# A change to a kernel

A Trainium2 kernel in raw Bass. Each change is traced through the code before it is run; then its result is given, and at the end why.

## The inputs

The reference program's inputs, by name, type and shape:

~~~text
x: float32 [6250, 256]
src: int32 [200000]
dst: int32 [200000]
L0_gnn_W: float32 [512, 256]
L0_gnn_b: float32 [256]
L0_mix_W_qkv: float32 [256, 768]
L0_mix_b_qkv: float32 [768]
L0_mix_W_out: float32 [256, 256]
L0_mix_b_out: float32 [256]
L0_ffn_router_w: float32 [8, 256]
L0_ffn_w1: float32 [8, 682, 256]
L0_ffn_w2: float32 [8, 256, 682]
L0_ffn_w3: float32 [8, 682, 256]
~~~

## The kernel

This version passes the check below. Parts that the changes do not touch are left out, as marked.

~~~python
import concourse.bass as bass
from concourse import mybir
from contextlib import ExitStack
P = 128
F32 = mybir.dt.float32
F16 = mybir.dt.float16
I32 = mybir.dt.int32
U32 = mybir.dt.uint32
ALU = mybir.AluOpType
ACT = mybir.ActivationFunctionType
AX = mybir.AxisListType
RMAX = bass.bass_isa.ReduceOp.max
NODES = 6250
C = 256
KC = C // P
TILES = -(-NODES // P)
NPAD = TILES * P
LAST = NODES - (TILES - 1) * P
EDGES = 200000
ET = -(-EDGES // P)
# ... lines 21 to 26 left out
EXP = 8
HID = 682
FULL = HID // P
HT_FULL = EXP * FULL
REST = HID - FULL * P
HT = HT_FULL + -(-EXP * REST // P)
HPAD = HT * P
MAIN = FULL * P
BT = 4
NB = BT * P
NODE_GROUPS = -(-TILES // BT)
FULL_GROUPS = TILES // BT
# ... lines 39 to 42 left out
TROW = 64
# ... lines 44 to 46 left out
REGION = -(-NODES // P) * P + P
BLOCKS = (2 * NODES + EXP * (P - 1)) // P
SPARE = BLOCKS - -(-2 * NODES // P)
XROWS = EXP * REGION + SPARE * P
XROW = 544
GATES_AT, ID_AT = 2 * C, 2 * C + 2 * EXP
# ... lines 53 to 55 left out
WEXP = W1W3 + 2 * KT * C
CHUNKS = 2 * KC * EXP // 2 + EXP + 1
STORED = 1
RING = 4
# ... lines 60 to 66 left out
PAIRS = P // 2
# ... lines 68 to 70 left out
OH = 8
GI = PAIRS // OH
# ... lines 73 to 76 left out
STEPS = BT * GI
def some(n):
    return not (isinstance(n, int) and n == 0)
# ... lines 80 to 92 left out
def chunk_count(c):
# ... lines 94 to 101 stand in the diff
            return ctx.enter_context(nc.semaphore(name))
# ... lines 103 to 107 left out
        XT = dram("xn_cols", (NPAD, C))
        XD = dram("routed", (XROWS, XROW // 2), I32)
        ACC = dram("summed", (NPAD + P, C))
        WD = dram("w_split", (EXP * P, WEXP), F16)
# ... lines 112 to 117 left out
        wexp = at("wexp", [P, EXP, WEXP], F16, 0)
# ... lines 119 to 134 left out
        GROUP = EXP * 2 * WEXP
        xt = at("xt", [P, 2, BT, C], F32, GROUP)
        xnt = at("xnt", [P, 2, BT, C], F32, GROUP + 8192)
# ... lines 138 to 142 left out
        xrow = at("xrow", [P, 2, BT, XROW], F16, GROUP + 40960)
# ... lines 144 to 156 left out
        sig = at("sig", [P, HID], F32, GROUP + 16384)
# ... lines 158 to 162 left out
        FIXED = GROUP + 50688
# ... lines 164 to 173 left out
        before = at("before", [P, P], F32, FIXED + 14144)
        ones = at("ones", [P, P], F32, FIXED + 14656)
        padrow = at("padrow", [P, XROW], F16, FIXED + 15168)
        lane = at("lane", [P, P], F16, FIXED + 16256)
        SMALL = FIXED + 16512
# ... lines 179 to 182 left out
        base = at("base", [P, TILES], F32, SMALL + 864)
        nodeid = at("nodeid", [P, BT * NODE_GROUPS], I32, SMALL + 1088)
        tab = at("tab", [P, 3, TROW], I32, SMALL + 1312)
# ... lines 186 to 188 left out
        edst = at("edst", [P, 1], I32, SMALL + 3424)
        edf = at("edf", [P, 1], F32, SMALL + 3456)
# ... lines 191 to 193 left out
        one = at("one", [P, 1], F32, SMALL + 4416)
        wmx = at("wmx", [P, 3 * LOADS], F32, SMALL + 4448)
        st = at("st", [P, 64], F32, SMALL + 4544)
# ... lines 197 to 199 left out
        held = at("held", [P, 8], F32, SMALL + 8992)
        spread = at("spread", [P, P], F32, SMALL + 9024)
        tops = at("tops", [P, P], F32, SMALL + 9536)
        offs8 = at("offs8", [P, EXP], F32, SMALL + 4832)
# ... lines 204 to 209 left out
        mask = at("mask", [P, BT, EXP], F32, SMALL + 5760)
        tally = at("tally", [P, BT, EXP], F32, SMALL + 5888)
        total = at("total", [P, EXP], F32, SMALL + 6016)
# ... lines 213 to 220 left out
        padi = at("padi", [P, EXP], I32, SMALL + 7904)
# ... lines 222 to 241 left out
        rng = rng_t[:, :]
        drow = drow_t[:, :, :]
# ... lines 244 to 249 stand in the diff
        PR = PQ[1]
# ... lines 251 to 264 left out
        s_tile = sems("s_tile", 2)
# ... lines 266 to 269 left out
        s_wl = sems("s_wl", EXP)
        s_x1st = sems("s_x1st", 2)
        s_scat = sems("s_scat", 2)
        s_fill = sem("s_fill")
# ... lines 274 to 304 left out
        s_mix = sem("s_mix")
# ... lines 306 to 308 left out
        s_ready = sem("s_ready")
# ... lines 310 to 320 left out
        s_agg = sem("s_agg")
        s_nei = sem("s_nei")
# ... lines 323 to 327 left out
        s_query_psum = sem("s_query_psum")
        s_neigh_psum = sem("s_neigh_psum")
        s_query = sem("s_query")
        s_neigh_t = sem("s_neigh_t")
        s_square = sem("s_square")
        s_query_norm = sem("s_query_norm")
        s_graph_psum = sem("s_graph_psum")
        s_value_psum = sem("s_value_psum")
        s_value = sem("s_value")
        s_square_psum = sem("s_square_psum")
        s_square_t = sem("s_square_t")
        s_graph = sem("s_graph")
        s_graph_norm = sem("s_graph_norm")
        s_attn_psum = sem("s_attn_psum")
        s_x1 = sem("s_x1")
        s_stat = sem("s_stat")
        s_norm2 = sem("s_norm2")
        s_norm2_psum = sem("s_norm2_psum")
# ... lines 346 to 349 left out
        s_exp = sem("s_exp")
# ... lines 351 to 356 stand in the diff
        s_h = sems("s_h", 2)
# ... lines 358 to 367 left out
        ds = bass.ds
        def halves_of(n):
            return [(j, range(2 * j, min(2 * j + 2, n))) for j in range((n + 1) // 2)]
        def rows_of(t, first, n):
            return t[ds(first * P, n * P), :].rearrange("(t p) c -> p t c", p=P)
# ... lines 373 to 397 left out
        def key_tiles(r):
            half, which = divmod(r - 2, 2)
            tiles = ((mine_a, mine_b), (late_a, late_b))[half][which]
# ... lines 401 to 414 stand in the diff
            with engine.Fori(1, BLOCKS // RING) as turn:
                for k in range(RING):
# ... lines 417 to 420 left out
        def _(sp):
# ... lines 422 to 452 left out
            def step(s, k, sizes):
                if n := sizes[0]:
                    sp.wait_ge(s_lnl, s + 1)
                    sp.dma_start(rows_of(XH, BT * s, n), xhb[k % 2][:, 0:n, :]).then_inc(s_xst[k % 2], 16)
                    sp.dma_start(xres[:, BT * s:BT * s + n, 0:2 * C], xhb[k % 2][:, 0:n, :]).then_inc(s_xst[k % 2], 16)
                    sp.wait_ge(s_lnc, s + 1)
                    sp.dma_start(rows_of(XT, BT * s, n), xtb[k % 2][:, 0:n, :]).then_inc(s_xst[k % 2], 16)
                for c in (2 * s + 4, 2 * s + 5):
                    if c < 3 * LOADS:
                        load_weights(c)
                if sizes[2] and s >= 2:
                    load_group(s + 2, (k + 2) % BT)
                if s == 3:
                    sp.wait_ge(s_mark, 1)
                    sp.dma_start(MARK, mark[:, :]).then_inc(s_mst, 16)
                if s == 4:
                    sp.wait_ge(s_comb, 1)
                    sp.dma_start(comb[0:P - 1, EJ * P:EJ * P + P], comb[1:P, 0:P]).then_inc(s_halo, 16)
                    sp.wait_ge(s_halo, 16)
                    to = EDGES_AT.rearrange("(p i) e -> p i e", i=PER)
                    windows = bass.AP(comb[:, :].tensor, comb[:, :].offset, [[EJ * P + P, P], [EDGE, PER], [1, P]])
                    for i in range(0, PER, PER // 4):
                        sp.dma_start(to[:, i:i + PER // 4, :], windows[:, i:i + PER // 4, :]).then_inc(s_est, 16)
            first_pass(step)
# ... lines 477 to 489 stand in the diff
                if c < 2 * KC * EXP // 2:
                    n, k = divmod(c, KC * EXP // 2)
                    first = (k // (EXP // 2)) * HPAD
# ... lines 493 to 505 left out
            def store_split(c):
# ... lines 507 to 519 left out
                else:
                    for h, part in enumerate(split(c)):
                        first = last_weight(h, FULL)
# ... lines 523 to 538 left out
            sp.wait_ge(s_wst[0], 16 * (CHUNKS // 2 + 2))
            sp.wait_ge(s_wst[1], 16 * (CHUNKS // 2))
            for e in range(STORED + 1):
                sp.dma_start(wexp[:, e, :], WD[e * P:(e + 1) * P, :]).then_inc(s_wl[e], 16)
            def node_group(g, par, sums):
# ... lines 544 to 564 stand in the diff
            for i in range(RING):
                load_block(i, i)
            for e in range(STORED + 1, EXP):
                sp.wait_ge(s_wl[e], 16)
                sp.sem_inc(s_ready, 1)
# ... lines 570 to 574 left out
            for i in range(BLOCKS - BLOCKS % RING - RING, BLOCKS - RING):
                sp.wait_ge(s_acc, 16 * i + 16)
# ... lines 577 to 583 stand in the diff
            for g in range(3):
                load_sums(g)
            for g in range(NODE_GROUPS):
# ... lines 587 to 589 left out
                for c in range(KC):
                    sp.wait_ge(s_outs[c], g + 1)
                    sp.sem_inc(s_sp, 1)
                    sp.dma_start(outT[c * P:(c + 1) * P, NB * g:NB * g + n], outs[:, g % 2, c, 0:n]).then_inc(s_out[g % 2], 16)
# ... lines 594 to 596 left out
        def _(pool):
# ... lines 598 to 630 left out
            def gather_extra(t):
                first = pool.value_load(tab[0:1, 0, ds(t, 1)], min_val=0, max_val=ET - 1)
                n = pool.value_load(tab[0:1, 1, ds(t, 1)], min_val=0, max_val=ET)
                done = pool.value_load(tab[0:1, 2, ds(t, 1)], min_val=0, max_val=ET * TILES)
                with pool.If(n > 0):
                    with pool.Fori(0, n) as i:
                        pool.wait_ge(s_xd, done + i + 1)
                        col = nc.s_assert_within(first + i, 0, ETW - 1,
                                                 skip_runtime_bounds_check_because="the table's counts end at the last edge tile")
                        pool.dma_start(esrc[:, :], srcT[:, ds(col, 1)], allow_slow_non_contiguous=True).then_inc(s_xi, 16)
                        pool.dma_start(edst[:, :], dstT[:, ds(col, 1)], allow_slow_non_contiguous=True).then_inc(s_xi, 16)
                        pool.wait_ge(s_xi, (done + i) * 32 + 32)
                        pool.sem_inc(s_xs, 1)
                        pool.indirect_dma_start(erow[:, 0:2 * C], None, XH,
                                                bass.IndirectOffsetOnAxis(ap=esrc[:, 0:1], axis=0)).then_inc(s_xr, 16)
# ... lines 646 to 653 stand in the diff
# ... lines 654 to 667 left out
            for par in range(2):
                pool.memset(xrow[:, par, :, ID_AT + 2:XROW], 0.0).then_inc(s_const, 1)
# ... lines 670 to 676 left out
# ... lines 677 to 687 stand in the diff
                pool.wait_ge(s_y, i + 1)
                if some(i):
# ... lines 690 to 696 left out
        def _(act):
            def round_out(s, r):
# ... lines 699 to 707 left out
                else:
                    _, keys, first, n = key_tiles(r)
# ... lines 710 to 714 left out
            def adjacency(t, q, i):
                act.wait_ge(s_used, GI * t + i + 3)
                if i == 0 and not (isinstance(t, int) and t < 2):
                    act.wait_ge(s_agg, t - 1)
                for j in range(2):
                    first = 2 * OH * i + OH * j
                    last = act.activation(adj[:, q % 2, :, first:first + OH],
                                          AB[j][:, 0:OH * TILES].rearrange("p (d a) -> p a d", a=TILES), ACT.Copy)
                last.then_inc(s_adj, 1)
# ... lines 724 to 768 left out
            def split_high(c):
                act.wait_ge(s_raw[c % 4], chunk_count(c))
                if c >= 2:
                    act.wait_ge(s_wst[c % 2], 16 * (c // 2))
                if c == CHUNKS - 1:
                    act.wait_ge(s_wst[1], 16 * (CHUNKS // 2))
                n = chunk_weight(c)
                act.activation(split(c)[0], raw(c), ACT.Copy, scale=cst[:, n:n + 1]).then_inc(s_whi, 1)
            act.wait_ge(s_xst[0], 48 * 7)
            act.wait_ge(s_xst[1], 48 * 6)
            for i in range(GI):
# ... lines 780 to 806 stand in the diff
                                act.activation(query[:, b_, :], query[:, b_, :], ACT.Square, accum_out=st[:, b_:b_ + 1])
                            act.drain().then_inc(s_square, 1)
                        if k == 6 + 2 * j:
# ... lines 810 to 820 stand in the diff
                            for m in tiles:
                                act.activation(x2[:, m, :], graph[:, m, :], ACT.Square, accum_out=st[:, 8 + m:9 + m])
                        if k == 22 + j:
# ... lines 824 to 827 left out
                            act.drain().then_inc(s_norm2, 1)
                    if k == 8:
                        act.drain().then_inc(s_query_norm, 1)
                    if k == 11:
# ... lines 832 to 846 stand in the diff
                    act.wait_ge(s_hid[a], i)
                o, m = (0, HALF) if a == 0 else (HALF, HID)
                act.activation(sig[:, o:m], H1[a][:, 0:m - o], ACT.Silu, scale=cst[:, 3:4]).then_inc(s_sig[a], 1)
# ... lines 850 to 866 left out
# ... lines 867 to 873 stand in the diff
                act.activation(outs[:, g % 2, 0, 0:n], bank[2 * (g % 2)][:, 0:n], ACT.Copy).then_inc(s_outs[0], 1)
        @block.tensor
        def _(pe):
# ... lines 877 to 882 left out
            def build(t, i):
                pe.wait_ge(s_hot, GI * t + i + 1)
                if some(t) or i:
                    pe.wait_ge(s_adj, GI * t + i)
                for w in range(OH):
                    last = pe.matmul(AB[w // 4][:, (w % 4) * AD:(w % 4 + 1) * AD], hot[:, i % 2, w // 2, 0:P, w % 2],
                                     hot[:, i % 2, w // 2, P:P + AD, w % 2],
                                     start=True, stop=True)
                last.then_inc(s_used, 1)
            def gather_sum(t, q, i, extra):
                A = AG[q % 2]
# ... lines 894 to 1012 left out
# ... lines 1013 to 1035 stand in the diff
                        pe.wait_ge(s_tile[par], 16 * (g - par) + 32)
                    if k == 2:
                        pe.wait_ge(s_slot, g)
                    if k < min(BT, n):
                        for c in range(KC):
                            last = pe.matmul(PQ[k // 2][:, half(k)], xnt[:, par, k, c * P:(c + 1) * P], wq_s[:, c, :],
# ... lines 1042 to 1048 stand in the diff
                        if k % 2 or k == n - 1:
                            last.then_inc(s_neigh_psum, 1)
# ... lines 1051 to 1058 stand in the diff
                        if m % 2 or m == n - 1:
                            last.then_inc(s_graph_psum, 1)
# ... lines 1061 to 1067 stand in the diff
                        if m % 2 or m == n - 1:
                            last.then_inc(s_value_psum, 1)
# ... lines 1070 to 1076 stand in the diff
                                        last = pe.transpose(PT[j][:, o:o + P], query[:, m, c * P:(c + 1) * P], ident[:, :])
                                last.then_inc(s_square_psum, 1)
# ... lines 1079 to 1086 stand in the diff
                        if m % 2 or m == n - 1:
                            last.then_inc(s_attn_psum, 1)
# ... lines 1089 to 1095 stand in the diff
                                        last = pe.transpose(PT[j][:, o:o + P], x2[:, m, c * P:(c + 1) * P], ident[:, :])
                                last.then_inc(s_norm2_psum, 1)
                    if k == 26:
                        pe.wait_ge(s_norm2_t, g + 1)
                        pe.wait_ge(s_slot, g)
                        for q_ in range(n):
                            for c in range(KC):
                                last = pe.matmul(PR[:, q_ * EXP:(q_ + 1) * EXP], turned[:, q_, c * P:(c + 1) * P], rw_s[:, c, :],
                                                 start=(c == 0), stop=(c == KC - 1))
# ... lines 1105 to 1118 stand in the diff
                pe.wait_ge(s_xb[k % RING], 4 * (i - k % RING) + 16 if not isinstance(i, int) else 16 * (i // RING) + 16)
                if some(i):
# ... lines 1121 to 1124 left out
            def first(i, k, a, e):
# ... lines 1126 to 1143 left out
            def second(i, k, e):
                for a in range(2):
                    pe.wait_ge(s_lo[a], i + 1)
                if some(i):
                    pe.wait_ge(s_y, i)
                for j in range(KT):
                    rows_ = P if j < FULL else REST
                    for n, (h, w) in enumerate(((0, 0), (0, 1), (1, 0))):
                        f = last_weight(w, j)
                        last = pe.matmul(YP[:, 0:C], hh[0:rows_, k % 2, h, j, :],
                                         wexp[0:rows_, ds(e, 1), f:f + C].rearrange("p e j -> p (e j)"),
                                         start=(j == 0 and n == 0), stop=(j == KT - 1 and n == 2))
                last.then_inc(s_yp, 1)
# ... lines 1157 to 1169 stand in the diff
                    turn_input(i + 1, k + 1)
# ... lines 1171 to 1183 stand in the diff
                        pe.wait_ge(s_outs[c], g - 1)
# ... lines 1185 to 1190 left out
        def _(dve):
            def link(_=None):
                dve.drain()
# ... lines 1194 to 1200 left out
            def rsqrt(y, v, t):
# ... lines 1202 to 1204 left out
                    refine(y, v, t)
# ... lines 1206 to 1211 stand in the diff
                dve.tensor_reduce(dmin, drow, AX.X, ALU.min)
# ... lines 1213 to 1218 left out
                dve.drain().then_inc(s_mark, 1)
# ... lines 1220 to 1277 left out
            def greatest(c, m):
                dve.wait_ge(s_w[m], 16 * (c // 4) + 16 if isinstance(c, int) else 4 * (c - m) + 16)
                dve.tensor_reduce(wmx[:, ds(c, 1)], wst[:, m * LCOL:(m + 1) * LCOL], AX.X, ALU.max, apply_absolute_value=True).then_inc(s_wm, 1)
            def centre(weights, cols):
# ... lines 1282 to 1286 left out
                for i, wgt in enumerate(weights):
                    dve.tensor_scalar(wgt, wgt, cols[:, 3 + i:4 + i], None, ALU.subtract)
            def range_table():
# ... lines 1290 to 1297 stand in the diff
                dve.tensor_copy(tab[:, 1, 0:TILES], run[0])
                dve.tensor_copy(rall[:, 0:TILES], run[0])
# ... lines 1300 to 1311 left out
            def step(s, k, sizes):
# ... lines 1313 to 1426 left out
            def weight_scales():
# ... lines 1428 to 1439 left out
                dve.tensor_scalar(cst[:, 5:6], cst[:, 5:6], p[:, 2:3], 2.0 ** -10, ALU.mult, ALU.mult)
# ... lines 1441 to 1447 stand in the diff
                    last = dve.tensor_tensor(hot[:, i % 2, :, o:o + n, :], count[:, None, o:o + n, :].broadcast_to(by_two),
                                             keys_[:, :, None, :].broadcast_to(by_two), ALU.is_equal)
                last.then_inc(s_hot, 1)
            def one_hots_extra(t, extra):
                with dve.If(extra > 0):
                    n = dve.value_load(tab[0:1, 1, ds(t, 1)], min_val=0, max_val=ET)
                    with dve.If(n > 0):
                        done = dve.value_load(tab[0:1, 2, ds(t, 1)], min_val=0, max_val=ET * TILES)
# ... lines 1456 to 1466 stand in the diff
                dve.reciprocal(sc[:, 35:36], sc[:, 34:35])
                link()
                dve.tensor_scalar(neigh[:, par, q, :], A[:, 0:C], sc[:, 35:36], 1.0 / XS, ALU.mult, ALU.mult)\
                    .then_inc(s_nei, 1)
            def split_low(c):
                dve.wait_ge(s_whi, c + 1)
                n = chunk_weight(c)
                high, low = split(c)
                dve.scalar_tensor_tensor(out=low, in0=raw(c), scalar=cst[:, n:n + 1], in1=high,
                                         op0=ALU.mult, op1=ALU.subtract).then_inc(s_wlo, 1)
                if c == CHUNKS - 4:
                    link()
                    dve.memset(wst[:, 0:EXP * C], 0.0).then_inc(s_wz, 1)
# ... lines 1480 to 1485 stand in the diff
            weight_scales()
# ... lines 1487 to 1507 left out
            for k in range(KC):
# ... lines 1509 to 1535 stand in the diff
# ... lines 1536 to 1538 left out
# ... lines 1539 to 1553 stand in the diff
                            for q_ in tiles:
                                dve.scalar_tensor_tensor(out=xt[:, par, q_, :], in0=graph[:, q_, :], scalar=st[:, 32 + q_:33 + q_],
# ... lines 1556 to 1562 stand in the diff
# ... lines 1563 to 1600 left out
                    if k == 21:
# ... lines 1602 to 1606 left out
                        dve.scalar_tensor_tensor(out=st[:, 20:20 + n], in0=mv[:, 0:n, 0], scalar=-1.0, in1=st[:, 16:16 + n],
                                                 op0=ALU.mult, op1=ALU.mult).then_inc(s_stat, 1)
# ... lines 1609 to 1622 stand in the diff
# ... lines 1623 to 1628 left out
                    if k == 29:
# ... lines 1630 to 1639 left out
                        dve.tensor_copy(tally[:, 0, :], total[:, :])
                        for q_ in range(n):
# ... lines 1642 to 1647 stand in the diff
# ... lines 1648 to 1661 left out
                    if k == 31:
# ... lines 1663 to 1669 left out
                        for j in range(2):
# ... lines 1671 to 1685 stand in the diff
# ... lines 1686 to 1739 left out
# ... lines 1740 to 1746 stand in the diff
# ... lines 1747 to 1784 left out
~~~

## The check

Each version is built for the chip and then run in the instruction-level simulator with its race detector on. The run must end, and the outputs must be finite and agree with the reference within bounds. A version can fail by a data race, a semaphore race, a deadlock, NaN or inf, wrong values, a read of memory that it has not written, or a refusal by the build. The simulator fills memory that was never written with NaN and refuses most reads of bytes that still belong to an earlier tile.

## Change 1, to the kernel above

~~~diff
--- before.py
+++ after.py
@@ -94,8 +94,18 @@
     return 16 * sum(chunk_dmas(k) for k in range(c + 1) if k % 4 == c % 4)
 def chunk_weight(c):
     return c // EXP if c < 2 * EXP else 2
+def load_size(g):
+    return min(BT, TILES - BT * g)
 def tiles_in(g):
-    return BT if not isinstance(g, int) else min(BT, TILES - BT * g)
+    return BT if some(g) else TILES - BT * (NODE_GROUPS - 1)
+def first_tile(g):
+    return BT * (g - 1) if some(g) else TILES - 1
+def turn_of(g, q):
+    return BT * g - 3 + q if some(g) else q
+def tile_at(t):
+    return t - 1 if some(t) else TILES - 1
+def halves_before(g):
+    return 2 * g - 1 if some(g) else 0
 def gnn_mix_moe(nc, x, srcT, dstT, dst_rows, Wg, bg, Wq, Wk, WvT, bq, bk, bv, Wo, bo, rwT, wT, outT):
     with ExitStack() as ctx:
         def sem(name):
@@ -244,6 +254,7 @@
         kidx, dmin, dmax = rng[:, 0:EJ], rng[:, 20:20 + EJ], rng[:, 40:40 + EJ]
         ra, rb = by_tile_t[:, 0, :, :], by_tile_t[:, 1, :, :]
         rloc, rall = rng[:, 100:100 + 2 * TILES], rng[:, 200:200 + 2 * TILES]
+        turned_ = rng[:, 440:440 + 2 * TILES]
         run = [rng[:, 300 + 64 * i:300 + 64 * i + TILES] for i in range(2)]
         bank = [ctx.enter_context(nc.psum_tensor(f"bank{i}", [P, 512], F32)) for i in range(8)]
         PQ, PT, AG, AB = bank[0:2], bank[2:4], (bank[5], bank[4]), bank[6:8]
@@ -351,6 +362,7 @@
         s_mask = sem("s_mask")
         s_rank = sem("s_rank")
         s_slot = sem("s_slot")
+        s_pads = sem("s_pads")
         s_blocks = sem("s_blocks")
         s_xtp = sem("s_xtp")
         s_xt = sem("s_xt")
@@ -401,14 +413,15 @@
             return tiles, (key_a, key_b)[which], HALVES[0] * P * half, HALVES[half]
         def first_pass(step):
             for s in range(NODE_GROUPS + 2):
-                step(s, s % BT, {i: tiles_in(s + i) if 0 <= s + i < NODE_GROUPS else 0 for i in range(-2, 3)})
+                step(s, s % BT, {i: load_size(s + i) if 0 <= s + i < NODE_GROUPS else 0 for i in range(-2, 3)})
         def node_groups(engine, body):
-            with engine.Fori(0, (FULL_GROUPS - 2) // 2) as turn:
+            for g in range(2):
+                body(g, g, STEPS)
+            with engine.Fori(0, (NODE_GROUPS - 5) // 2) as turn:
                 for par in range(2):
-                    body(2 * turn + par, par, STEPS)
-            for g in range((FULL_GROUPS - 2) // 2 * 2, NODE_GROUPS):
-                left = TILES - BT * (g + 1)
-                body(g, g % 2, GI * max(0, min(BT, left)))
+                    body(2 * turn + 2 + par, par, STEPS)
+            for g in range(NODE_GROUPS - 3, NODE_GROUPS):
+                body(g, g % 2, STEPS if g < NODE_GROUPS - 1 else 0)
         def blocks(engine, body):
             for k in range(RING):
                 body(k, k)
@@ -477,13 +490,13 @@
             def load_nodes(g, par):
                 n = tiles_in(g)
                 if not isinstance(g, int) or g > 1:
-                    sp.wait_ge(s_norm2, 2 * (g - 1))
+                    sp.wait_ge(s_norm2, halves_before(g - 1))
                     sp.sem_inc(s_sp, 1)
-                    sp.wait_ge(s_value_psum, 2 * (g - 1))
+                    sp.wait_ge(s_value_psum, halves_before(g - 1))
                     sp.sem_inc(s_sp, 1)
                     sp.wait_ge(s_x1st[par], 8 * (g - par))
-                sp.dma_start(xt[:, par, 0:n, :], rows_of(x, BT * g, n)).then_inc(s_tile[par], 16)
-                sp.dma_start(xnt[:, par, 0:n, :], rows_of(XT, BT * g, n)).then_inc(s_tile[par], 16)
+                sp.dma_start(xt[:, par, 0:n, :], rows_of(x, first_tile(g), n)).then_inc(s_tile[par], 16)
+                sp.dma_start(xnt[:, par, 0:n, :], rows_of(XT, first_tile(g), n)).then_inc(s_tile[par], 16)
             def load_raw(c):
                 if c >= 4:
                     sp.wait_ge(s_wlo, c - 3)
@@ -544,21 +557,23 @@
                 n = tiles_in(g)
                 sp.wait_ge(s_x1, g + 1)
                 sp.sem_inc(s_sp, 1)
-                sp.dma_start(rows_of(ACC, BT * g, n), xt[:, par, 0:n, :]).then_inc(s_x1st[par], 16)
+                sp.dma_start(rows_of(ACC, first_tile(g), n), xt[:, par, 0:n, :]).then_inc(s_x1st[par], 16)
                 if not (isinstance(g, int) and g + 2 >= NODE_GROUPS):
                     load_nodes(g + 2, par)
+                if isinstance(g, int) and g == NODE_GROUPS - 2:
+                    sp.wait_ge(s_pads, 1)
+                    for e in range(EXP):
+                        first = sp.value_load(padi[0:1, e:e + 1], min_val=e * REGION, max_val=e * REGION + NODES - NB)
+                        sp.dma_start(XD[ds(first, NB + P), :].rearrange("(k p) c -> p k c", p=P),
+                                     padrow[:, :].bitcast(I32)[:, None, :].broadcast_to((P, BT + 1, XROW // 2))).then_inc(s_fill, 16)
             node_groups(sp, node_group)
-            sp.wait_ge(s_blocks, 1)
-            for e in range(EXP):
-                first = sp.value_load(padi[0:1, e:e + 1], min_val=e * REGION, max_val=e * REGION + NODES)
-                sp.dma_start(XD[ds(first, P), :], padrow[:, :].bitcast(I32)).then_inc(s_fill, 16)
             for e in range(STORED + 1):
                 sp.wait_ge(s_wl[e], 16)
                 sp.sem_inc(s_ready, 1)
             for par in range(2):
                 sp.wait_ge(s_x1st[par], 16 * ((NODE_GROUPS + 1 - par) // 2))
                 sp.wait_ge(s_scat[par], 2 * 16 * sum(tiles_in(g) for g in range(par, NODE_GROUPS, 2)))
-            sp.wait_ge(s_fill, 16 * (SPARE + 1 + EXP))
+            sp.wait_ge(s_blocks, 1)
             def load_block(i, k):
                 first = sp.value_load(rowi[0:1, ds(i, 1)], min_val=0, max_val=XROWS - P)
                 sp.dma_start(xb[:, k, :].bitcast(I32), XD[ds(first, P), :]).then_inc(s_xb[k], 16)
@@ -577,7 +592,7 @@
                 load_block(i + RING, i % RING)
             sp.wait_ge(s_acc, 16 * BLOCKS)
             def load_sums(g):
-                n = tiles_in(g)
+                n = load_size(g)
                 if g >= 4:
                     sp.wait_ge(s_turn, g - 3)
                 sp.dma_start(sums_in[:, g // 2 % 2, g % 2, 0:n, :], rows_of(ACC, BT * g, n)).then_inc(s_sum[g % 4], 16)
@@ -646,8 +661,10 @@
             def scatter(g, par):
                 pool.wait_ge(s_slot, g + 1)
                 pool.sem_inc(s_pool, 1)
+                if isinstance(g, int) and g == NODE_GROUPS - 1:
+                    pool.wait_ge(s_fill, 16 * (SPARE + 1 + EXP))
                 for q in range(tiles_in(g)):
-                    rows_ = LAST if isinstance(g, int) and BT * g + q == TILES - 1 else P
+                    rows_ = P if some(g) else LAST
                     for k in range(2):
                         pool.indirect_dma_start(XD, bass.IndirectOffsetOnAxis(ap=sloti[0:rows_, par, k, q:q + 1], axis=0),
                                                 xrow[0:rows_, par, q, :].bitcast(I32), None).then_inc(s_scat[par], 16)
@@ -677,11 +694,10 @@
             pool.wait_ge(s_xst[0], 48 * 7)
             pool.wait_ge(s_xst[1], 48 * 6)
             pool.wait_ge(s_tab, 1)
-            for t in range(BT):
-                gather_extra(t)
+            gather_extra(0)
             def node_group(g, par, sums):
                 for q in range(sums // GI):
-                    gather_extra(BT * (g + 1) + q)
+                    gather_extra(turn_of(g + 1, q))
                 scatter(g, par)
             node_groups(pool, node_group)
             def block_(i, k):
@@ -780,27 +796,30 @@
                 adjacency(0, 0, i)
             act.wait_ge(s_kx, TILES)
             act.wait_ge(s_cst, 1)
-            for k in range(STEPS):
-                q, i = divmod(k, GI)
-                adjacency(q + 1, q + 1, i)
-                if k < CHUNKS:
-                    split_high(k)
+            for i in range(GI):
+                adjacency(1, 1, i)
             def node_group(g, par, sums):
                 n = tiles_in(g)
                 for k in range(STEPS):
                     q, i = divmod(k, GI)
-                    t = BT * (g + 1) + q + 1
+                    t = turn_of(g + 1, q) + 1
                     if k < sums and not (isinstance(t, int) and t >= TILES):
-                        adjacency(t, q + 1, i)
+                        adjacency(t, q, i)
+                    if not some(g) and k < CHUNKS:
+                        split_high(k)
+                    if k == 0 and isinstance(g, int) and g == NODE_GROUPS - 1:
+                        act.wait_ge(s_agg, TILES)
+                        for e in range(STORED + 1, EXP):
+                            act.dma_start(wexp[:, e, :], WD[e * P:(e + 1) * P, :]).then_inc(s_wl[e], 16)
                     for j, tiles in halves_of(n):
                         both = slice(tiles[0], tiles[-1] + 1)
                         a, b_ = tiles[0], tiles[-1]
                         if k == 2 + 2 * j:
-                            act.wait_ge(s_neigh_psum, 2 * g + j + 1)
+                            act.wait_ge(s_neigh_psum, halves_before(g) + j + 1)
                             act.activation(turned[:, both, :], PT[j][:, 0:len(tiles) * C].rearrange("p (t c) -> p t c", c=C), ACT.Copy)\
                                 .then_inc(s_neigh_t, 1)
                         if k == 4 + 2 * j:
-                            act.wait_ge(s_query, 2 * g + j + 1)
+                            act.wait_ge(s_query, halves_before(g) + j + 1)
                             act.activation(query[:, a, :], query[:, a, :], ACT.Square, accum_out=st[:, a:a + 1])
                         if k == 5 + 2 * j:
                             if b_ > a:
@@ -810,11 +829,11 @@
                             for m in tiles:
                                 act.activation(x2[:, m, :], query[:, m, :], ACT.Square, accum_out=st[:, 4 + m:5 + m])
                         if k == 8 + 2 * j:
-                            act.wait_ge(s_graph, 2 * g + j + 1)
+                            act.wait_ge(s_graph, halves_before(g) + j + 1)
                             act.activation(graph[:, both, :], graph[:, both, :], ACT.Relu)
                             act.drain()
                         if k == 9 + j:
-                            act.wait_ge(s_square_psum, 2 * g + j + 1)
+                            act.wait_ge(s_square_psum, halves_before(g) + j + 1)
                             act.activation(turned[:, both, :], PT[j][:, 0:len(tiles) * C].rearrange("p (t c) -> p t c", c=C), ACT.Copy)\
                                 .then_inc(s_square_t, 1)
                         if k == 9 + 2 * j:
@@ -832,15 +851,14 @@
                         act.drain().then_inc(s_graph_norm, 1)
                     if k == 24:
                         if not isinstance(g, int) or g > 1:
-                            act.wait_ge(s_scat[par], 2 * BT * 8 * (g - par))
+                            act.wait_ge(s_scat[par], 64 * (g - par) - 96 * (1 - par))
                         act.activation(xrow[:, par, 0:n, 0:C], x2[:, 0:n, :], ACT.Copy, scale=XS).then_inc(s_high, 1)
                     if k == 29:
                         act.wait_ge(s_less, g + 1)
                         act.activation(ex[:, 0:n, :], less[:, 0:n, :], ACT.Exp).then_inc(s_exp, 1)
             node_groups(act, node_group)
-            act.wait_ge(s_blocks, 1)
-            for e in range(STORED + 1, EXP):
-                act.dma_start(wexp[:, e, :], WD[e * P:(e + 1) * P, :]).then_inc(s_wl[e], 16)
+            act.activation(sig[:, 0:1], one[:, :], ACT.Silu)
+            act.drain()
             def silu(i, a):
                 act.wait_ge(s_h[a], i + 1)
                 if some(i):
@@ -867,7 +885,7 @@
             blocks(act, block_)
             high(BLOCKS - 1, BLOCKS - 1, 1)
             for g in range(NODE_GROUPS):
-                n = tiles_in(g) * P
+                n = load_size(g) * P
                 act.wait_ge(s_turn, g + 1)
                 if g >= 2:
                     act.wait_ge(s_out[g % 2], 16 * KC * (g // 2))
@@ -1013,23 +1031,21 @@
             pe.wait_ge(s_xst[1], 48 * 6)
             pe.wait_ge(s_tab, 1)
             extra = pe.value_load(tab[0:1, 0, TROW - 1:TROW], min_val=0, max_val=1)
-            for q in range(BT):
-                if q == 1:
-                    pe.wait_ge(s_mix, 1)
-                for i in range(GI):
-                    build(q + 1, i)
-                    gather_sum(q, q, i, extra)
+            for i in range(GI):
+                build(1, i)
+                gather_sum(0, 0, i, extra)
+            pe.wait_ge(s_mix, 1)
             def half(q):
                 return slice((q % 2) * C, (q % 2) * C + C)
             def node_group(g, par, sums):
                 n = tiles_in(g)
                 for k in range(STEPS):
                     q, i = divmod(k, GI)
-                    t = BT * (g + 1) + q
+                    t = turn_of(g + 1, q)
                     if k < sums:
                         if not (isinstance(t, int) and t + 1 >= TILES):
                             build(t + 1, i)
-                        gather_sum(t, q, i, extra)
+                        gather_sum(t, q + 1, i, extra)
                     if k == 0:
                         pe.wait_ge(s_x1, g)
                         pe.wait_ge(s_norm2_t, g)
@@ -1042,7 +1058,7 @@
                                              start=(c == 0), stop=(c == KC - 1))
                         if k % 2 or k == n - 1:
                             last.then_inc(s_query_psum, 1)
-                        pe.wait_ge(s_nei, BT * g + k + 2)
+                        pe.wait_ge(s_nei, turn_of(g, k) + 2)
                         for c in range(KC):
                             o = (k % 2) * C + c * P
                             last = pe.transpose(PT[k // 2][:, o:o + P], neigh[:, par, k, c * P:(c + 1) * P], ident[:, :])
@@ -1051,8 +1067,8 @@
                     if 4 <= k < 4 + n:
                         m = k - 4
                         if m % 2 == 0:
-                            pe.wait_ge(s_neigh_t, 2 * g + m // 2 + 1)
-                            pe.wait_ge(s_query, 2 * g + m // 2 + 1)
+                            pe.wait_ge(s_neigh_t, halves_before(g) + m // 2 + 1)
+                            pe.wait_ge(s_query, halves_before(g) + m // 2 + 1)
                         for c in range(2 * KC):
                             lhs = xnt[:, par, m, c * P:(c + 1) * P] if c < KC else turned[:, m, (c - KC) * P:(c - KC + 1) * P]
                             last = pe.matmul(PQ[m // 2][:, half(m)], lhs, wg_s[:, c, :], start=(c == 0), stop=(c == 2 * KC - 1))
@@ -1061,7 +1077,7 @@
                     if 8 <= k < 8 + n:
                         m = k - 8
                         if m % 2 == 0:
-                            pe.wait_ge(s_graph, 2 * g + m // 2 + 1)
+                            pe.wait_ge(s_graph, halves_before(g) + m // 2 + 1)
                         for c in range(KC):
                             last = pe.matmul(PQ[m // 2][:, half(m)], xnt[:, par, m, c * P:(c + 1) * P], wvo[:, c, :],
                                              start=(c == 0), stop=(c == KC - 1))
@@ -1070,7 +1086,7 @@
                     if k in (8, 9):
                         for j, tiles in halves_of(n):
                             if j == k - 8:
-                                pe.wait_ge(s_square, 2 * g + j + 1)
+                                pe.wait_ge(s_square, halves_before(g) + j + 1)
                                 for m in tiles:
                                     for c in range(KC):
                                         o = (m % 2) * C + c * P
@@ -1079,8 +1095,8 @@
                     if 12 <= k < 12 + n:
                         m = k - 12
                         if m % 2 == 0:
-                            pe.wait_ge(s_square_t, 2 * g + m // 2 + 1)
-                            pe.wait_ge(s_value, 2 * g + m // 2 + 1)
+                            pe.wait_ge(s_square_t, halves_before(g) + m // 2 + 1)
+                            pe.wait_ge(s_value, halves_before(g) + m // 2 + 1)
                         for c in range(KC):
                             last = pe.matmul(PQ[m // 2][:, half(m)], turned[:, m, c * P:(c + 1) * P], mix[:, c, :],
                                              start=(c == 0), stop=(c == KC - 1))
@@ -1089,7 +1105,7 @@
                     if k in (23, 24):
                         for j, tiles in halves_of(n):
                             if j == k - 23:
-                                pe.wait_ge(s_norm2, 2 * g + j + 1)
+                                pe.wait_ge(s_norm2, halves_before(g) + j + 1)
                                 for m in tiles:
                                     for c in range(KC):
                                         o = (m % 2) * C + c * P
@@ -1105,14 +1121,12 @@
                         last.then_inc(s_logits, 1)
                     if k == 30:
                         pe.wait_ge(s_mask, g + 1)
-                        rows_ = LAST if isinstance(g, int) and g == NODE_GROUPS - 1 else P
+                        rows_ = P if some(g) else LAST
                         o = PR[:, 32:32 + n * EXP]
                         pe.matmul(o, before[0:rows_, :], mask[0:rows_, 0:n, :].rearrange("p q e -> p (q e)"), start=True, stop=False)
                         last = pe.matmul(o, ones[:, :], tally[:, 0:n, :].rearrange("p q e -> p (q e)"), start=False, stop=True)
-                        if rows_ == LAST:
-                            o = PR[:, 64:64 + EXP]
-                            pe.matmul(o, ones[0:LAST, :], mask[0:LAST, 0, :], start=True, stop=False)
-                            last = pe.matmul(o, ones[:, :], tally[:, 0, :], start=False, stop=True)
+                        if isinstance(g, int) and g >= NODE_GROUPS - 2:
+                            last = pe.matmul(PR[:, 64:64 + EXP], ones[:, :], total[:, :], start=True, stop=True)
                         last.then_inc(s_rank, 1)
             node_groups(pe, node_group)
             def turn_input(i, k):
@@ -1157,13 +1171,20 @@
             def expert(i):
                 return pe.value_load(expi[0:1, ds(i, 1)], min_val=0, max_val=EXP - 1)
             pe.wait_ge(s_blocks, 2)
+            run = {}
             def block_(i, k):
+                if k == 0:
+                    run.clear()
+                    run[0] = expert(i)
+                    pe.wait_ge(s_ready, run[0] + 1)
                 if not some(i):
                     turn_input(0, 0)
-                e = expert(i)
-                pe.wait_ge(s_ready, e + 1)
+                e = run[k]
                 pe.wait_ge(s_xt, i + 1)
                 first(i, k, 0, e)
+                if k < RING - 1 and not (isinstance(i, int) and i == BLOCKS - 1):
+                    run[k + 1] = expert(i + 1)
+                    pe.wait_ge(s_ready, run[k + 1] + 1)
                 if some(i):
                     turn_hidden(i - 1, 1)
                 if not (isinstance(i, int) and i == BLOCKS - 1):
@@ -1171,13 +1192,13 @@
                 first(i, k, 1, e)
                 turn_hidden(i, 0)
                 if some(i):
-                    second(i - 1, k - 1, expert(i - 1))
+                    second(i - 1, k - 1, run[k - 1] if k else expert(i - 1))
             blocks(pe, block_)
             turn_hidden(BLOCKS - 1, 1)
-            second(BLOCKS - 1, BLOCKS - 1, expert(BLOCKS - 1))
+            second(BLOCKS - 1, BLOCKS - 1, run[(BLOCKS - 1) % RING])
             pe.wait_ge(s_y, BLOCKS)
             for g in range(NODE_GROUPS):
-                n = tiles_in(g)
+                n = load_size(g)
                 pe.wait_ge(s_sum[g % 4], 16 * (g // 4) + 16)
                 if g >= 2:
                     for c in range(KC):
@@ -1206,6 +1227,7 @@
                 link()
             dve.sem_inc(s_zero, 1)
             dve.memset(tab[:, :, :], 0)
+            dve.memset(st[:, :], 1.0)
             dve.wait_ge(s_const, 12)
             def ranges():
                 dve.wait_ge(s_rng, 16)
@@ -1290,8 +1312,13 @@
                 dve.wait_ge(s_rall, 1)
                 dve.tensor_scalar(rall[:, 0:TILES], rall[:, 0:TILES], -1.0, float(ET - 1), ALU.mult, ALU.min)
                 link()
-                dve.tensor_copy(tab[:, 0, 0:TILES], rall[:, 0:TILES])
-                dve.tensor_tensor(run[0], rall[:, TILES:2 * TILES], rall[:, 0:TILES], ALU.subtract)
+                dve.tensor_copy(turned_[:, 1:TILES], rall[:, 0:TILES - 1])
+                dve.tensor_copy(turned_[:, 0:1], rall[:, TILES - 1:TILES])
+                dve.tensor_copy(turned_[:, TILES + 1:2 * TILES], rall[:, TILES:2 * TILES - 1])
+                dve.tensor_copy(turned_[:, TILES:TILES + 1], rall[:, 2 * TILES - 1:2 * TILES])
+                link()
+                dve.tensor_copy(tab[:, 0, 0:TILES], turned_[:, 0:TILES])
+                dve.tensor_tensor(run[0], turned_[:, TILES:2 * TILES], turned_[:, 0:TILES], ALU.subtract)
                 link()
                 dve.tensor_scalar(run[0], run[0], held[:, 3:4], 0.0, ALU.mult, ALU.max)
                 link()
@@ -1441,7 +1468,7 @@
                 dve.drain().then_inc(s_cst, 1)
             def one_hots(t, i):
                 dve.wait_ge(s_used, GI * t + i + 1)
-                first = PAIRS * t + OH * i
+                first = PAIRS * tile_at(t) + OH * i
                 for o, n, key in ((0, P, key_b), (P, AD, key_a)):
                     by_two = (P, OH // 2, n, 2)
                     keys_ = key[:, ds(first, OH)].rearrange("p (w two) -> p w two", two=2)
@@ -1456,11 +1483,11 @@
                         with dve.Fori(0, n) as k:
                             dve.wait_ge(s_xs, done + k + 1)
                             dve.wait_ge(s_xd, done + k + 1)
-                            dve.tensor_scalar(edf[:, :], edst[:, :], base[:, ds(t, 1)], None, ALU.subtract)
+                            dve.tensor_scalar(edf[:, :], edst[:, :], base[:, ds(tile_at(t), 1)], None, ALU.subtract)
                             dve.drain()
                             dve.tensor_scalar(ehot[:, :], lane[:, :], edf[:, 0:1], None, ALU.is_equal).then_inc(s_xh, 1)
-            def neighbours(t, q, par):
-                A = AG[q % 2]
+            def neighbours(t, turn, q, par):
+                A = AG[turn % 2]
                 dve.wait_ge(s_agg, t + 1)
                 dve.tensor_scalar(sc[:, 34:35], A[:, C:C + 1], 1.0, None, ALU.max)
                 link()
@@ -1480,6 +1507,7 @@
             extra_flag()
             extra = dve.value_load(tab[0:1, 0, TROW - 1:TROW], min_val=0, max_val=1)
             dve.wait_ge(s_const, 20)
+            dve.tensor_scalar(held[:, 6:7], nodeid[:, TILES - 1:TILES], float(NODES), None, ALU.is_lt)
             for i in range(GI):
                 one_hots(0, i)
             one_hots(1, 0)
@@ -1509,27 +1537,25 @@
                 last = dve.tensor_scalar(mix[:, k, :], mix[:, k, :], sc[:, 8 + k:9 + k], float(NODES) ** -0.5,
                                          ALU.mult, ALU.mult)
             dve.drain().then_inc(s_mix, 1)
-            for k in range(STEPS):
-                q, i = divmod(k, GI)
-                q1, i1 = divmod(k + 1, GI)
-                one_hots(q1 + 1, i1)
+            for i in range(GI):
+                q1, i1 = divmod(i + 1, GI)
+                one_hots(1 + q1, i1)
                 if i == 0:
-                    one_hots_extra(q, extra)
-                if k < CHUNKS:
-                    split_low(k)
-                if i == GI - 1:
-                    neighbours(q, q, 0)
+                    one_hots_extra(0, extra)
+            neighbours(0, 0, 0, 0)
             def node_group(g, par, sums):
                 n = tiles_in(g)
                 bt = (P, n, EXP)
                 for k in range(STEPS):
                     q, i = divmod(k, GI)
                     q1, i1 = divmod(k + 1, GI)
-                    t = BT * (g + 1) + q1 + 1
+                    t = turn_of(g + 1, q1) + 1
                     if k < sums and not (isinstance(t, int) and t >= TILES):
                         one_hots(t, i1)
                     if k < sums and i == 0:
-                        one_hots_extra(BT * (g + 1) + q, extra)
+                        one_hots_extra(turn_of(g + 1, q), extra)
+                    if not some(g) and k < CHUNKS:
+                        split_low(k)
                     if k == 1:
                         dve.wait_ge(s_tile[par], 16 * (g - par) + 32)
                     for j, tiles in halves_of(n):
@@ -1539,15 +1565,15 @@
                         if k == 1 + j:
                             dve.tensor_tensor(xt[:, par, both, :], xt[:, par, both, :], co_b[:, None, :].broadcast_to(bias), ALU.add)
                         if k == 3 + 2 * j:
-                            dve.wait_ge(s_query_psum, 2 * g + j + 1)
+                            dve.wait_ge(s_query_psum, halves_before(g) + j + 1)
                             dve.tensor_tensor(query[:, both, :], tiles4(PQ[j][:, 0:m * C]), bq_b[:, None, :].broadcast_to(bias),
                                               ALU.add).then_inc(s_query, 1)
                         if k == 7 + 2 * j:
-                            dve.wait_ge(s_graph_psum, 2 * g + j + 1)
+                            dve.wait_ge(s_graph_psum, halves_before(g) + j + 1)
                             dve.tensor_tensor(graph[:, both, :], tiles4(PQ[j][:, 0:m * C]), bg_b[:, None, :].broadcast_to(bias),
                                               ALU.add).then_inc(s_graph, 1)
                         if k == 11 + 2 * j:
-                            dve.wait_ge(s_value_psum, 2 * g + j + 1)
+                            dve.wait_ge(s_value_psum, halves_before(g) + j + 1)
                             dve.tensor_tensor(xt[:, par, both, :], tiles4(PQ[j][:, 0:m * C]), xt[:, par, both, :], ALU.add)
                             dve.drain().then_inc(s_value, 1)
                         if k == 16 + j:
@@ -1556,7 +1582,7 @@
                                                          in1=xt[:, par, q_, :], op0=ALU.mult, op1=ALU.add)
                             link()
                         if k == 18 + j:
-                            dve.wait_ge(s_attn_psum, 2 * g + j + 1)
+                            dve.wait_ge(s_attn_psum, halves_before(g) + j + 1)
                             for q_ in tiles:
                                 dve.scalar_tensor_tensor(out=xt[:, par, q_, :], in0=PQ[j][:, (q_ % 2) * C:(q_ % 2) * C + C],
                                                          scalar=st[:, 24 + q_:25 + q_], in1=xt[:, par, q_, :],
@@ -1609,14 +1635,14 @@
                     if k == 25:
                         for j, tiles in halves_of(n):
                             m = len(tiles)
-                            dve.wait_ge(s_norm2_psum, 2 * g + j + 1)
+                            dve.wait_ge(s_norm2_psum, halves_before(g) + j + 1)
                             last = dve.tensor_copy(turned[:, 2 * j:2 * j + m, :], tiles4(PT[j][:, 0:m * C]))
                         last.then_inc(s_norm2_t, 1)
                     if k == 26:
                         dve.wait_ge(s_high, g + 1)
                         dve.scalar_tensor_tensor(out=xrow[:, par, 0:n, C:2 * C], in0=x2[:, 0:n, :], scalar=XS,
                                                  in1=xrow[:, par, 0:n, 0:C], op0=ALU.mult, op1=ALU.subtract)
-                        dve.tensor_copy(xrow[:, par, 0:n, ID_AT:ID_AT + 2].bitcast(I32), nodeid[:, ds(BT * g, n), None])
+                        dve.tensor_copy(xrow[:, par, 0:n, ID_AT:ID_AT + 2].bitcast(I32), nodeid[:, ds(first_tile(g), n), None])
                     if k == 28:
                         dve.wait_ge(s_logits, g + 1)
                         dve.tensor_copy(logit[:, 0:n, :], PR[:, 0:n * EXP].rearrange("p (q e) -> p q e", e=EXP))
@@ -1642,6 +1668,9 @@
                             link()
                             to = tally[:, q_ + 1, :] if q_ + 1 < n else total[:, :]
                             dve.tensor_tensor(to, tally[:, q_, :], mask[:, q_, :], ALU.add)
+                        if not some(g):
+                            link()
+                            dve.tensor_scalar(total[:, :], total[:, :], held[:, 6:7], None, ALU.mult)
                         dve.drain().then_inc(s_mask, 1)
                     if k == 30:
                         dve.wait_ge(s_exp, g + 1)
@@ -1671,15 +1700,17 @@
                             dve.tensor_reduce(slot[:, j, 0:n], where[:, j, 0:n, :], AX.X, ALU.add)
                         link()
                         dve.tensor_copy(sloti[:, par, :, 0:n], slot[:, :, 0:n])
+                        if isinstance(g, int) and g == NODE_GROUPS - 2:
+                            dve.tensor_tensor(padi[:, :], PR[:, 64:64 + EXP], offs8[:, :], ALU.add)
+                            dve.drain().then_inc(s_pads, 1)
                         dve.drain().then_inc(s_slot, 1)
                     if k < sums and i == GI - 1:
-                        neighbours(BT * (g + 1) + q, q, 1 - par)
+                        neighbours(turn_of(g + 1, q), q + 1, q, 1 - par)
             node_groups(dve, node_group)
             c8 = [cnt[:, EXP * j:EXP * (j + 1)] for j in range(8)]
             be = (P, EXP, BLOCKS)
             dve.tensor_copy(c8[0], PR[:, 64:64 + EXP])
             link()
-            dve.tensor_tensor(padi[:, :], c8[0], offs8[:, :], ALU.add)
             dve.tensor_scalar(c8[1].bitcast(I32), c8[0], float(P - 1), None, ALU.add)
             link()
             dve.tensor_scalar(c8[2].bitcast(I32), c8[1].bitcast(I32), 0x7FFFFFFF - (P - 1), None, ALU.bitwise_and)
@@ -1740,7 +1771,7 @@
             low(BLOCKS - 1, BLOCKS - 1, 1)
             result(BLOCKS - 1, BLOCKS - 1)
             for g in range(NODE_GROUPS):
-                n = tiles_in(g) * P
+                n = load_size(g) * P
                 dve.wait_ge(s_turn, g + 1)
                 if g >= 2:
                     dve.wait_ge(s_out[g % 2], 16 * KC * (g // 2))
~~~

### Trace

1. Hunks in order.
- Helpers: `load_size` is the old `tiles_in`; new `tiles_in`, `first_tile`, `turn_of`, `tile_at`, `halves_before`.
- `turned_` = `rng[:, 440:538]`; new semaphore `s_pads`.
- `first_pass` uses `load_size`; `node_groups` becomes 2 static, a loop, 3 static.
- SP: new counts and rows in `load_nodes`; pad fill of 640 rows inside group 11; final `s_fill` wait replaced by `s_blocks`.
- Pool: scatter of group 12 waits `s_fill`; `LAST` moves to group 0; `gather_extra` by turn.
- ACT: one turn ahead of the groups, `split_high` inside group 0, `wexp` loads at group 12, new `s_scat` count, a Silu into `sig[:, 0:1]`.
- PE: turn numbering, halves, rank matmuls, expert registers in `run`.
- DVE: `st` memset, rotated table, `held[:, 6:7]`, masked `total`, `padi` in group 11.

2. Constants: TILES 49, LAST 106, NODE_GROUPS 13, GI 8, STEPS 32, CHUNKS 25, BLOCKS 105, SPARE 7, REGION 6400. Group 0 has one tile, 48; group g ≥ 1 has tiles 4(g-1) to 4(g-1)+3, so group 12 ends at 47. The loop runs (13-5)//2 = 4 trips, groups 2 to 9, then 10, 11, 12. Parity is kept by `2 * turn + 2 + par`. Every tile appears once.

3. Are the half counts right? `halves_before`: 0, 1, 3, ..., 23. Group 0 gives one half, and PE increments on `k % 2 or k == n - 1`. Group 1 first waits for 2, group 12 for 24. `load_nodes(2)` waits for `halves_before(1)` = 1, the halves of group 0, whose buffers it replaces. `s_tile`: group 2 needs 16·2+32 = 64, two loads of 32. These agree.

4. `s_scat` at ACT `k == 24`: parity 0, g = 2 gives 128-96 = 32, one tile with two scatters of 16; g = 4 gives 160 = 32+128; parity 1, g = 3 gives 128. SP's final totals are 25 and 24 tiles times 32. They close.

5. Gather turns. PE does `gather_sum(0, 0, ...)` on AG[0]; group g then takes turn 4g+1+q with argument q+1, the same parity as the turn. `neighbours(..., q + 1, q, 1 - par)` reads the same bank. ACT calls `adjacency(t, q, i)` with t = 4g+2+q, parity q, so `adj` slots alternate by turn. DVE: the prologue issues one-hots of turn 1 from 1 to 7 and of turn 2 at 0; group 0, k = 0 continues at (2, 1). In group 11, t = 49 and 50 are skipped. `s_nei` is waited at turn+2, the former count with the tile replaced by the turn. No drift.

6. Tile data by turn: `first = PAIRS * tile_at(t)` and `base[:, ds(tile_at(t), 1)]` take tile 48 at turn 0. `tab` is rotated by `turned_` in the same order, a `link()` standing before its reads. Does tile 48's key exist before `one_hots(0, 0)`? Its half of the keys comes from a later round of `key_tiles`; the wait that covers it is in lines left out, so no fault is shown. The width of `rng_t` is also left out.

7. Group 0 runs beside the weight split. At k DVE waits `s_whi >= k+1`; ACT reaches `split_high(k)` in the same step, before its group work. Raw load c waits `s_wlo >= c-3`, and the last split waits for 12 odd stores, the last from `split_low(23)` at k = 23, before k = 24. Can SP be stuck? DVE at k = 1 needs `s_tile[0]`. `load_nodes(0)` has no wait, but its call lies in lines left out; were it after all chunks this would hang. Aliases of the split buffers are likewise unseen. Both stay residual risks.

8. Counting. In group 0 `total` is multiplied by `held[:, 6:7]` after a link, so lanes 106 up add nothing to later tallies. `nodeid[:, 48:49]` is read after `s_const >= 20`. The rank matmul takes 106 rows for group 0. `PR[:, 64:72]` becomes the sum of `total` over partitions: through group 11 at g = 11, all at g = 12. The Trainium skill says a `first_mm` write clears bits over its whole bank; the rank group is already complete when it starts, so nothing is lost. Group 12 writes PR only after waiting `s_slot >= 12`, which follows the `padi` read.

9. Fill. Rows start at e·6400+count after group 11, at most 5738 within the region; 5738+640 = 6378 < 6400. Group 12 adds at most 512 per expert, so at least 128 pad rows remain after it. Could a fill land on top of a real row? Rows of groups 0 to 11 lie below `padi`; those of group 12 are scattered after `pool.wait_ge(s_fill, 16 * (SPARE + 1 + EXP))` = 256, the eight new fills plus the constant's former eight. SP's lost `s_fill` wait is covered through the last scatter on `s_scat[0]`. The broadcast source repeats a row, which the skill's DMA page allows; the destination names each element once. SP's stop on `s_pads` blocks nothing: tile loads for group 12 went out in group 10.

10. `wexp` for e ≥ 2 is loaded at group 12 after `s_agg >= 49`, when no build or gather remains. Is a live group buffer underneath? `wexp` ends at GROUP and the printed xt, xnt and xrow lie above it. WD's stores were waited by SP before group 2's tile load, which reaches ACT through `s_tile`. `sig[:, 0:1]` at GROUP+16384 may share bytes with a group buffer; ACT has passed `s_less >= 13` by then, behind DVE's read of `x2` at k = 26 and behind PE's logits.

11. `st` set to 1.0 gives group 0's unwritten columns finite values; its early order against other users of `st` is not printed, but ACT's group work follows later DVE increments.

12. PE `run`: each ring start clears it; k = 0 uses `expert(i - 1)`, later k use `run[k - 1]`. Block 104 has k = 0, and the tail uses `run[104 % 4]` = `run[0]`. The extra `s_ready` waits depend on SP and ACT loads issued without waiting for PE's expert blocks. The name is local to that engine's function. No cycle.

13. Any remaining `tiles_in` uses in unprinted lines cannot be checked.

14. Weighing: the riskiest access is the 640-row fill against scattered rows, closed by the `s_fill` wait before group 12's scatter. All printed counts agree. The doubts are unseen placement of `load_nodes(0)`, split-buffer aliases, late keys and `rng_t`'s width. The forecast is a pass.

Verdict before the run: it passes the check (chance of passing: 75 in 100).

### Result

The version passed the check. It also gave the right result on a Trainium2 chip.

## Why change 1 passed

A near version read memory that it had not written, or went out of bounds:

~~~text
RuntimeError: Attempt to read data for sbuf tensor st_124 (id: 82) accessed memory that's partially uninitialized
~~~

From that version to this one:

~~~diff
--- before.py
+++ after.py
@@ -1228,4 +1228,5 @@
             dve.sem_inc(s_zero, 1)
             dve.memset(tab[:, :, :], 0)
+            dve.memset(st[:, :], 1.0)
             dve.wait_ge(s_const, 12)
             def ranges():
~~~

The place most easily broken is group 0. The new order starts with a single tile: `tiles_in(0)` is `TILES - BT * (NODE_GROUPS - 1)` = 1. Per-tile statistics such as `accum_out=st[:, 4 + m:5 + m]` then fill one column of each set of four.

In the kernel before the change, group 0 had four tiles, so all four columns were written before the one-tile group came last. A fixed-width read there would have met old but written columns.

The near version lacks only `dve.memset(st[:, :], 1.0)` and stops with `st_124` "partially uninitialized". Its message reports a read of `st` bytes that were only partly written; with one tile in group 0, these are most simply written and unwritten columns. The reader is not named and is not among the printed lines; likely it is a fixed-width step of the normalisation.

The memset covers all 64 columns and stands early on the Vector queue, before `dve.wait_ge(s_const, 12)`. Extra columns then hold 1.0 or a later value. The printed readers `st[:, 16:16 + n]`, `st[:, 24 + q_:25 + q_]` and `st[:, 32 + q_:33 + q_]` stop at the group's tiles, so through them the filler does not reach the results.

The rule, that a read such as this one of `st` must cover only written bytes, comes from the check and the message. The changed version also gave the right result on a chip; no chip run of the near version is shown.

The trace in hindsight. Step 11 decided the case: it saw that the memset fills group 0's unwritten `st` columns, but named no read that needs them, and step 14 ranked the 640-row fill above it. The recounts hold: 23 halves before group 12, 25 and 24 tiles of scatters, 5738 + 640 = 6378 below 6400, 256 for `s_fill`, and `run[0]` for block 104.

Steps 6, 7, 11 and 13 rested partly on left-out lines. The pass shows no fault from tile 48's keys, the width of `rng_t`, the placement of `load_nodes(0)`, the early order of the `st` memset, or any remaining `tiles_in` uses. The simulator's race detector reported nothing on the split-buffer aliases.

To carry over. When a partial group is moved from last to first, check each per-tile scratch tensor for reads wider than that group's tile count: full groups no longer write those columns beforehand, so an initial write must cover them or the read must stop at the group's tiles.
